# A change to a kernel

A Trainium2 kernel in Tile for eight cores. Each change is traced through the code before it is run; then its result is given, and at the end why.

## The inputs

From the reference program:

~~~python
kernel_name = 'mk_adj_ffn_d1_adj_r2_cd444f'
~~~

The reference program's inputs, by name, type and shape, before any split over the cores:

~~~text
x: bfloat16 [128, 128, 128]
adj: bfloat16 [128, 128, 128]
L0_gnn_W: bfloat16 [128, 128]
L0_gnn_b: bfloat16 [128]
L0_gnn_alpha: bfloat16 [1]
L0_ffn_gamma: bfloat16 [128]
L0_ffn_beta: bfloat16 [128]
L0_ffn_Wr: bfloat16 [128, 8]
L0_ffn_br: bfloat16 [8]
L0_ffn_W1: bfloat16 [8, 128, 256]
L0_ffn_b1: bfloat16 [8, 256]
L0_ffn_W2: bfloat16 [8, 256, 128]
L0_ffn_b2: bfloat16 [8, 128]
~~~

## The kernel

This version passes the check below.

~~~python
from contextlib import ExitStack
from concourse import bass, mybir
from concourse.kernels.custom_comms.operand import get_peer_info
from concourse.libnrt import PhysicalAddress, logical_to_physical_core_id
F32 = mybir.dt.float32
BF16 = mybir.dt.bfloat16
ALU = mybir.AluOpType
ACTF = mybir.ActivationFunctionType
ENG = mybir.EngineType
N_CORES = 8
NB = 16
P = 128
E = 8
NU = 2 * E
LN_EPS = 1e-5
FFN_EPS = 1e-5
ALPHA_MIN = 1e-10
GROUPS = ((0, 2), (2, 4), (6, 4), (10, 4), (14, 2))
LOADS = ("a0", "x0", "al", "a1", "x1", "w", "gam", "p0", "wr", "w1", "br", "a2", "x2", "w2", "b2", "p1", "p2",
         "a3", "x3", "p3", "a4", "x4", "p4")
NG = len(GROUPS)
T_FIRST = 12.0
STEP = {2: 0.45, 4: 0.68}
SLACK, HOP = 1.5, 0.2
PE_WARM = 15.5
HELP = 2
EARLY = (10.0, 3.0, 3.0, 3.0, 3.0)
WB_EARLY = (2.0, 2.0, 2.0, 2.0, 2.0)
HOLD = (-1.69, 0.39, -1.06, -6.26)
NUDGE = ()
FORCE = {}
IDLE = (6.0, 23.6)
SLOTS = {"s": 3, "h": 3, "y": 2, "hg": 20, "hw": 10}
LAT = {"pe": 0.2, "act": 0.19, "dve": 0.17, "pool": 0.1, "sp": 1.95, "ext": 0.0}
SAME = {"pe": 0.0, "act": 0.06, "dve": 0.13, "pool": 0.1, "sp": 0.0}
def input_shard_spec():
    chip = ("core_a", "core_b", "hbm")
    return {"x": (chip, None, None), "adj": (chip, None, None)}
class Task:
    def __init__(self, engs, fn, deps=(), due=None, alloc=None, free=(), at=0.0, lag=0.0):
        self.engs = engs
        self.fn, self.deps, self.due = fn, [d for d in deps if d is not None], due
        self.alloc, self.free, self.at, self.lag = alloc, free, at, lag
        self.eng = self.end = None
        self.succ = []
def plan(tasks, idle_pe):
    for t in tasks:
        for d in t.deps:
            d.succ.append(t)
    idle_from, idle_to = IDLE
    seen = {}
    def due(t):
        if t in seen:
            return seen[t]
        best = t.due if t.due is not None else 1e9
        for u in t.succ:
            cost = min(u.engs.values())
            best = min(best, due(u) - SLACK * (cost + HOP))
        seen[t] = best
        return best
    for t in tasks:
        due(t)
    for i, t in enumerate(tasks):
        seen[t] = (round(10 * seen[t]) + (NUDGE[i] if NUDGE else 0)) / 10.0
        if i in FORCE:
            t.engs = dict([list(t.engs.items())[FORCE[i] - 1]])
    left = {t: len(t.deps) for t in tasks}
    pend = [t for t in tasks if not t.deps]
    slots = dict(SLOTS)
    freed = []
    busy = {"pe": 0.0, "act": 2.5, "dve": 0.0, "pool": 3.6, "sp": 0.0}
    order, now = [], 0.0
    n_left = len(tasks)
    def ready_at(t, eng):
        r = t.at
        for d in t.deps:
            r = max(r, d.end + (SAME[eng] if d.eng == eng else LAT[d.eng]) + t.lag)
        return r
    def holds_up(t, eng):
        d = t.engs[eng]
        for u in pend:
            if u is not t and next(iter(u.engs)) == eng and seen[u] < seen[t] - HOLD[2]:
                r = ready_at(u, eng)
                if now < r < now + min(HOLD[0] * d, HOLD[1]) and seen[u] < r + HOLD[3]:
                    return True
        return False
    while n_left:
        for f in [f for f in freed if f[0] <= now]:
            slots[f[1]] += 1
            freed.remove(f)
        for eng in busy:
            if busy[eng] > now:
                continue
            cand = [t for t in pend if eng in t.engs and ready_at(t, eng) <= now
                    and (t.alloc is None or slots[t.alloc] > 0)]
            if not cand:
                if eng == "pe" and idle_from <= now < idle_to and slots["y"] > 0:
                    order.append(Task({"pe": 0.107}, idle_pe))
                    order[-1].eng = "pe"
                    busy[eng] = now + 0.107
                continue
            first = [t for t in cand if next(iter(t.engs)) == eng]
            pool = first
            if not first:
                other = [t for t in cand if busy[next(iter(t.engs))] > now + 0.05]
                pool = sorted(other, key=lambda t: seen[t])[HELP:] if eng == "pool" else other
            pool = [t for t in pool if not holds_up(t, eng)]
            if not pool:
                continue
            t = min(pool, key=lambda t: seen[t])
            pend.remove(t)
            t.eng, t.end = eng, now + t.engs[eng] * (1.625 if eng == "pe" and now < PE_WARM else 1.0)
            busy[eng] = t.end
            if t.alloc:
                slots[t.alloc] -= 1
            for p in t.free:
                freed.append((t.end + 0.2, p))
            order.append(t)
            n_left -= 1
            for u in t.succ:
                left[u] -= 1
                if not left[u]:
                    pend.append(u)
        nxt = [b for b in busy.values() if b > now] + [f[0] for f in freed if f[0] > now]
        for t in pend:
            nxt += [r for r in (ready_at(t, e) for e in t.engs) if r > now]
        now = min(nxt + ([now + 0.05] if idle_from <= now < idle_to else []))
        assert now < 500.0
    return order
def kernel(tc, ins, outs):
    nc = tc.nc
    out = outs[0]
    x, adj = ins["x"], ins["adj"]
    with ExitStack() as es:
        const = es.enter_context(tc.sbuf_pool(name="const", bufs=1))
        grp = es.enter_context(tc.sbuf_pool(name="grp", bufs=1))
        hgp = es.enter_context(tc.sbuf_pool(name="hgp", bufs=SLOTS["hg"]))
        hwp = es.enter_context(tc.sbuf_pool(name="hwp", bufs=SLOTS["hw"]))
        ps_s = es.enter_context(tc.psum_pool(name="ps_s", bufs=SLOTS["s"]))
        ps_h = es.enter_context(tc.psum_pool(name="ps_h", bufs=SLOTS["h"]))
        ps_y = es.enter_context(tc.psum_pool(name="ps_y", bufs=SLOTS["y"]))
        recv = [grp.tile([P, N_CORES - 1, B // 2, 2 * P], BF16, name=f"recv{gi}") for gi, (b0, B) in enumerate(GROUPS)]
        cc = es.enter_context(tc.collective(replica_groups=[list(range(8))], shared_outs=[r[:] for r in recv], sems=NG))
        es.enter_context(tc.manual_schedule(engines={ENG.PE, ENG.Activation, ENG.DVE, ENG.Pool, ENG.SP}))
        class G:
            pass
        gs = []
        first_due = T_FIRST
        for gi, (b0, B) in enumerate(GROUPS):
            g = G()
            g.i, g.b0, g.B, g.R, g.T = gi, b0, B, B // 2, B * P
            g.due0, g.step = first_due, STEP[B]
            first_due += NU * g.step
            def t(name, shape, dt, gi=gi):
                return grp.tile(shape, dt, name=f"{name}{gi}")
            g.a = t("a", [P, B, P], BF16)
            g.x = t("x", [P, B, P], BF16)
            g.xp = t("xp", [P, g.R, 2, P], BF16)
            g.at = t("at", [P, B, P], BF16)
            g.us = t("us", [P, B, P], BF16)
            g.dg = t("dg", [P, B, P], BF16)
            g.xb = t("xb", [P, B, P], F32)
            g.hs = t("hs", [P, B, P], BF16)
            g.x1 = t("x1", [P, B, P], F32)
            g.y = t("y", [P, B, P], BF16)
            g.yT = t("yT", [P, B * P], BF16)
            g.wT8 = t("wT8", [E, B * P], BF16)
            g.wB = t("wB", [P, E, B * P], BF16)
            g.xo = t("xo", [P, g.R, 2, P], BF16)
            for n in ("adeg", "q", "var2", "rs2", "hsum", "nm", "nm2"):
                setattr(g, n, t(n, [P, B], F32))
            g.rsd = t("rsd", [P, 2 * B], F32)
            g.dcp = t("dcp", [P, 2 * B], F32)
            g.deg = t("deg", [P, 2 * B], F32)
            g.mv = t("mv", [P, B, 2], F32)
            g.mv2 = t("mv2", [P, B, 2], F32)
            g.st = t("st", [P, B, 6], F32)
            g.st2 = t("st2", [P, B, 6], F32)
            for n in ("mx", "z", "th", "mk"):
                setattr(g, n, t(n, [P, B, E], F32))
            g.wv = t("wv", [P, B, E], BF16)
            gs.append(g)
        def load_a(g, eng):
            eng.dma_start(out=g.a[:], in_=adj[g.b0:g.b0 + g.B].rearrange("b n m -> n b m"))
        def load_x(g, eng):
            eng.dma_start(out=g.x[:], in_=x[g.b0:g.b0 + g.B].rearrange("b n f -> n b f"))
        def load_xp(g, eng):
            eng.dma_start(out=g.xp[:].rearrange("p r j f -> p r (j f)"),
                          in_=x[g.b0:g.b0 + g.B].flatten().rearrange("(r q k) -> q r k", q=P, k=2 * P))
        w_raw = const.tile([P, P], BF16, name="w_raw")
        bbc = const.tile([P, P], BF16, name="bbc")
        al = const.tile([P, 1], BF16, name="al")
        gb = const.tile([P, 2], BF16, name="gb")
        wr = const.tile([P, E], BF16, name="wr")
        br = const.tile([1, E], BF16, name="br")
        b2 = const.tile([E, P], BF16, name="b2")
        b1r = const.tile([E, 2 * P], BF16, name="b1r")
        w1 = const.tile([P, E, 2 * P], BF16, name="w1")
        w2 = const.tile([P, E, 2, P], BF16, name="w2")
        def load_c(eng, out_, in_):
            eng.dma_start(out=out_, in_=in_)
        consts = {
            "al": lambda e: load_c(e, al[:], ins["L0_gnn_alpha"][:].partition_broadcast(P)),
            "w": lambda e: load_c(e, w_raw[:], ins["L0_gnn_W"][:, :]),
            "gam": lambda e: load_c(e, gb[:, 0:1], ins["L0_ffn_gamma"][:].unsqueeze(1)),
            "wr": lambda e: load_c(e, wr[:], ins["L0_ffn_Wr"][:, :]),
            "br": lambda e: load_c(e, br[:], ins["L0_ffn_br"][:].unsqueeze(0)),
            "w1": lambda e: load_c(e, w1[:], ins["L0_ffn_W1"][:, :, :].rearrange("e d h -> d e h")),
            "w2": lambda e: load_c(e, w2[:], ins["L0_ffn_W2"][:, :, :].rearrange("e (h c) d -> h e c d", c=2)),
            "b2": lambda e: load_c(e, b2[:], ins["L0_ffn_b2"][:, :]),
        }
        took = {"al": 0.06, "w": 0.37, "gam": 0.11, "wr": 0.24, "w1": 1.56, "br": 0.05, "w2": 1.56, "b2": 0.01}
        at_of, clock = {}, 1.26
        for ld in LOADS:
            eng = nc.scalar if ld == "x0" else nc.sync
            if ld in consts:
                consts[ld](eng)
                clock += took[ld]
            else:
                g = gs[int(ld[-1])]
                {"a": load_a, "x": load_x, "p": load_xp}[ld[0]](g, eng)
                clock += (0.1 if ld[0] == "p" else 0.18) * g.B + (0.14 if ld == "x0" else 0.18 if ld == "a1" else 0.0)
            at_of[ld] = clock + 0.9
        ident = const.tile([P, P], BF16, name="ident")
        nc.gpsimd.memset(ident[:], 1.0)
        nc.gpsimd.affine_select(out=ident[:], in_=ident[:], compare_op=ALU.is_equal, fill=0.0,
                                base=0, pattern=[[-1, P]], channel_multiplier=1)
        mhalf = const.tile([P, NB], F32, name="mhalf")
        nc.gpsimd.memset(mhalf[:], -0.5)
        nc.gpsimd.dma_start(out=bbc[:], in_=ins["L0_gnn_b"][:].partition_broadcast(P))
        nc.gpsimd.dma_start(out=gb[:, 1:2], in_=ins["L0_ffn_beta"][:].unsqueeze(1))
        nc.gpsimd.dma_start(out=b1r[:], in_=ins["L0_ffn_b1"][:, :])
        ones1 = const.tile([1, P], BF16, name="ones1")
        nc.vector.memset(ones1[:], 1.0)
        onec = const.tile([P, 1], BF16, name="onec")
        nc.vector.memset(onec[:], 1.0)
        warm = const.tile([P, 1], F32, name="warm")
        nc.scalar.activation(out=warm[:], in_=onec[:], func=ACTF.Gelu_apprx_tanh)
        alf = const.tile([P, 1], F32, name="alf")
        gbf = const.tile([P, 2], F32, name="gbf")
        wT = const.tile([P, P], BF16, name="wT")
        b1c = const.tile([P, E, 2], F32, name="b1c")
        tasks = []
        eng_of = {"pe": nc.tensor, "act": nc.scalar, "dve": nc.vector, "pool": nc.gpsimd, "sp": nc.sync}
        def add(engs, fn, *deps, **kw):
            t = Task(engs, fn, deps, **kw)
            tasks.append(t)
            return t
        def evac(eng, out_ap, in_ap):
            if eng is nc.scalar:
                eng.copy(out=out_ap, in_=in_ap)
            else:
                eng.tensor_copy(out=out_ap, in_=in_ap)
        V = {"dve": 0.075}
        t_alf = add(V, lambda e: e.tensor_scalar(out=alf[:], in0=al[:], scalar1=ALPHA_MIN, scalar2=None, op0=ALU.max),
                    at=at_of["al"] + 0.1)
        box = {}
        def f(e):
            box["wt"] = ps_s.tile([P, P], BF16, name="wt_ps", tag="s")
            e.transpose(box["wt"][:], w_raw[:], ident[:])
        t_wt = add({"pe": 0.066}, f, at=at_of["w"] + 0.05, alloc="s")
        t_wT = add({"act": 0.25, "dve": 0.2}, lambda e: evac(e, wT[:], box["wt"][:]), t_wt, free=("s",))
        t_gam = add({"dve": 0.075}, lambda e: e.tensor_copy(out=gbf[:], in_=gb[:]), at=at_of["gam"] + 0.1)
        def f(e):
            b1_ps = box["b1"] = ps_s.tile([P, E, 2], F32, name="b1_ps", tag="s")
            for c in range(2):
                e.matmul(b1_ps[:, :, c], lhsT=b1r[:, c::2], rhs=ident[0:E, 0:E], start=True, stop=True)
        t_b1 = add({"pe": 0.06}, f, at=at_of["w1"], alloc="s")
        t_b1c = add({"dve": 0.09}, lambda e: e.tensor_copy(out=b1c[:], in_=box["b1"][:]), t_b1, free=("s",))
        def stage1(g, ta, tx, txp):
            B, R = g.B, g.R
            k = B / 4.0
            cold = 0.066
            def f(e):
                g.at_ps = ps_s.tile([P, B, P], BF16, name="at_ps", tag="s")
                for b in range(B):
                    e.transpose(g.at_ps[:, b, :], g.a[:, b, :], ident[:])
            t_at = add({"pe": B * cold}, f, at=ta, alloc="s")
            t_ate = add({"act": 0.05 + 0.43 * k, "dve": 0.06 + 0.27 * k}, lambda e: evac(e, g.at[:], g.at_ps[:]), t_at,
                        free=("s",))
            def f(e):
                g.deg_ps = ps_s.tile([P, 2 * B], F32, name="deg_ps", tag="s")
                for b in range(B):
                    e.matmul(g.deg_ps[:, b:b + 1], lhsT=g.at[:, b, :], rhs=onec[:], start=True, stop=True)
                for b in range(B):
                    e.matmul(g.deg_ps[:, B + b:B + b + 1], lhsT=g.at[:, b - b % 2:b - b % 2 + 2, b % 2::2], rhs=onec[:],
                             start=True, stop=True)
            t_dg = add({"pe": 0.022 * 2 * B}, f, t_ate, alloc="s")
            t_dc = add({"dve": 0.085}, lambda e: e.tensor_copy(out=g.dcp[:], in_=g.deg_ps[:]), t_dg, free=("s",))
            t_deg = add(V, lambda e: e.scalar_tensor_tensor(out=g.deg[:], in0=g.dcp[:], scalar=0.0, in1=g.dcp[:],
                                                            op0=ALU.is_equal, op1=ALU.add), t_dc)
            t_bn = [add({"dve": 0.2}, lambda e, b=b: e.bn_stats(out=g.st[:, b, :], in_=g.x[:, b, :]), at=tx)
                    for b in range(B)]
            t_mv = [add(V, lambda e, b=b: e.bn_aggr(out=g.mv[:, b, :], in_=g.st[:, b, :]), t_bn[b]) for b in range(B)]
            t_ad = add({"dve": 0.13}, lambda e: e.tensor_scalar(out=g.adeg[:], in0=g.deg[:, :B], scalar1=alf[:],
                                                                scalar2=None, op0=ALU.mult), t_deg, t_alf)
            if g.i < 2:
                t_q = add(V, lambda e: e.scalar_tensor_tensor(out=g.q[:], in0=g.mv[:, :, 1], scalar=LN_EPS,
                                                              in1=g.deg[:, :B], op0=ALU.add, op1=ALU.mult), t_deg, *t_mv)
                t_rs = add({"pool": 0.34 + 0.16 * B}, lambda e: e.tensor_tensor(
                    out=g.rsd[:, :B], in0=g.q[:], in1=mhalf[:, :B], op=ALU.pow), t_q)
                t_d = add({"pool": 0.34 + 0.16 * B}, lambda e: e.tensor_tensor(
                    out=g.rsd[:, B:], in0=g.deg[:, B:], in1=mhalf[:, :B], op=ALU.pow), t_deg)
            else:
                t_q = add(V, lambda e: e.scalar_tensor_tensor(
                    out=g.deg[:, :B], in0=g.mv[:, :, 1], scalar=LN_EPS, in1=g.deg[:, :B], op0=ALU.add, op1=ALU.mult), t_ad,
                    *t_mv)
                t_rs = t_d = add({"pool": 0.34 + 0.16 * 2 * B}, lambda e: e.tensor_tensor(
                    out=g.rsd[:], in0=g.deg[:], in1=mhalf[:, :2 * B], op=ALU.pow), t_q)
            t_dia = add({"pool": 0.15 + 0.11 * B}, lambda e: e.affine_select(
                out=g.dg[:], in_=g.adeg[:].unsqueeze(2).to_broadcast([P, B, P]), compare_op=ALU.is_equal, fill=0.0, base=0,
                pattern=[[0, B], [-1, P]], channel_multiplier=1), t_ad)
            t_xb = add({"pool": 0.27 * B, "dve": 0.06 + 0.135 * B}, lambda e: e.tensor_tensor(
                out=g.xb[:], in0=g.xp[:].rearrange("p r j f -> p (r j) f"),
                in1=bbc[:].unsqueeze(1).to_broadcast([P, B, P]), op=ALU.add), at=txp)
            t_un = add(V, lambda e: e.scalar_tensor_tensor(out=g.nm[:], in0=g.mv[:, :, 0], scalar=-1.0, in1=g.rsd[:, :B],
                                                           op0=ALU.mult, op1=ALU.mult), t_rs, *t_mv)
            def norm(out_, in_, scale, bias, dve, *deps):
                def f(e):
                    if e is nc.scalar:
                        e.activation(out=out_, in_=in_, func=ACTF.Identity, scale=scale, bias=bias)
                    else:
                        e.tensor_scalar(out=out_, in0=in_, scalar1=scale, scalar2=bias, op0=ALU.mult, op1=ALU.add)
                return add({"dve": dve, "act": 0.387}, f, *deps)
            t_us = [norm(g.us[:, b, :], g.x[:, b, :], g.rsd[:, b:b + 1], g.nm[:, b:b + 1], 0.223, t_un) for b in range(B)]
            def f(e):
                g.h_ps = ps_s.tile([P, R, 2, 2, 64], F32, name="h_ps", tag="s")
                for b in range(B):
                    e.matmul(g.h_ps[:, b // 2, :, b % 2, :], lhsT=g.us[:, b, :], rhs=g.at[:, b, :].rearrange("p (m j) -> p j m", j=2),
                             start=True, stop=False)
                    e.matmul(g.h_ps[:, b // 2, :, b % 2, :], lhsT=g.us[:, b, :], rhs=g.dg[:, b, :].rearrange("p (m j) -> p j m", j=2),
                             start=False, stop=True)
            t_h = add({"pe": 2 * B * cold}, f, t_dia, t_ate, *t_us, alloc="s")
            t_hs = add({"act": 0.05 + 0.43 * k, "dve": 0.06 + 0.54 * k}, lambda e: evac(
                e, g.hs[:], g.h_ps[:].rearrange("p r j c m -> p (r j) (c m)")), t_h, free=("s",))
            def f(e):
                g.o_ps = ps_s.tile([P, B, P], F32, name="o_ps", tag="s")
                for b in range(B):
                    e.matmul(g.o_ps[:, b, :], lhsT=g.hs[:, b, :], rhs=wT[:], start=True, stop=True)
            t_o = add({"pe": B * cold}, f, t_hs, t_wT, alloc="s")
            t_x1 = [add({"dve": 0.263}, lambda e, b=b: e.scalar_tensor_tensor(
                out=g.x1[:, b, :], in0=g.o_ps[:, b, :], scalar=g.rsd[:, B + b:B + b + 1], in1=g.xb[:, b, :], op0=ALU.mult,
                op1=ALU.add), t_o, t_xb, t_d, free=("s",) if b == B - 1 else ()) for b in range(B)]
            for p, q in zip(t_x1, t_x1[1:]):
                q.deps.append(p)
            t_bn2 = [add({"dve": 0.2}, lambda e, b=b: e.bn_stats(out=g.st2[:, b, :], in_=g.x1[:, b, :]), t_x1[b])
                     for b in range(B)]
            t_mv2 = [add(V, lambda e, b=b: e.bn_aggr(out=g.mv2[:, b, :], in_=g.st2[:, b, :]), t_bn2[b]) for b in range(B)]
            t_v2 = add(V, lambda e: e.tensor_scalar(out=g.var2[:], in0=g.mv2[:, :, 1], scalar1=1.0 + FFN_EPS,
                                                    scalar2=LN_EPS * FFN_EPS, op0=ALU.mult, op1=ALU.add), *t_mv2)
            t_rs2 = add({"pool": 0.34 + 0.16 * B}, lambda e: e.tensor_tensor(out=g.rs2[:], in0=g.var2[:],
                                                                            in1=mhalf[:, :B], op=ALU.pow), t_v2)
            t_nm = add(V, lambda e: e.scalar_tensor_tensor(out=g.nm2[:], in0=g.mv2[:, :, 0], scalar=-1.0, in1=g.rs2[:],
                                                           op0=ALU.mult, op1=ALU.mult), t_rs2, *t_mv2)
            t_y = [norm(g.y[:, b, :], g.x1[:, b, :], g.rs2[:, b:b + 1], g.nm2[:, b:b + 1], 0.256, t_nm) for b in range(B)]
            def f(e):
                g.yt_ps = ps_s.tile([P, B, P], BF16, name="yt_ps", tag="s")
                for b in range(B):
                    e.transpose(g.yt_ps[:, b, :], g.y[:, b, :], ident[:])
            t_yt = add({"pe": B * cold}, f, *t_y, alloc="s")
            def f(e):
                o_, i_ = g.yT[:].rearrange("p (b n) -> p b n", b=B), g.yt_ps[:]
                if e is nc.scalar:
                    e.activation(out=o_, in_=i_, func=ACTF.Identity, scale=gbf[:, 0:1], bias=gbf[:, 1:2])
                else:
                    e.tensor_scalar(out=o_, in0=i_, scalar1=gbf[:, 0:1], scalar2=gbf[:, 1:2], op0=ALU.mult, op1=ALU.add)
            g.t_yT = add({"act": 0.28 + 0.43 * k, "dve": 0.09 + 0.54 * k}, f, t_yt, t_gam, free=("s",),
                         due=g.due0 - EARLY[g.i])
            def f(e):
                g.l_ps = ps_s.tile([P, B, E], F32, name="l_ps", tag="s")
                e.matmul(g.l_ps[:], lhsT=ones1[:], rhs=br[:].unsqueeze(1).to_broadcast([1, B, E]), start=True, stop=False,
                         skip_group_check=True)
                for b in range(B):
                    e.matmul(g.l_ps[:, b, :], lhsT=g.yT[:, b * P:(b + 1) * P], rhs=wr[:], start=False, stop=(b == B - 1),
                             skip_group_check=True)
            t_l = add({"pe": 0.025 * B + 0.025}, f, g.t_yT, at=at_of["br"], alloc="s")
            t_mx = [add(V, lambda e, b=b: e.max(out=g.mx[:, b, :], in_=g.l_ps[:, b, :]), t_l) for b in range(B)]
            t_hsum = add(V, lambda e: e.tensor_add(out=g.hsum[:], in0=g.mx[:, :, 0], in1=g.mx[:, :, 1]), *t_mx)
            t_mk = add({"dve": 0.1}, lambda e: e.tensor_tensor(
                out=g.mk[:], in0=g.l_ps[:], in1=g.mx[:, :, 1:2].to_broadcast([P, B, E]), op=ALU.is_ge), *t_mx)
            t_z = add({"dve": 0.1}, lambda e: e.scalar_tensor_tensor(
                out=g.z[:], in0=g.l_ps[:], scalar=2.0, in1=g.hsum[:].unsqueeze(2).to_broadcast([P, B, E]), op0=ALU.mult,
                op1=ALU.subtract), t_hsum, t_mk, free=("s",))
            t_th = add({"act": 0.12}, lambda e: e.activation(out=g.th[:], in_=g.z[:], func=ACTF.Tanh, scale=0.5), t_z)
            t_wv = add({"dve": 0.1}, lambda e: e.scalar_tensor_tensor(out=g.wv[:], in0=g.th[:], scalar=1.0, in1=g.mk[:],
                                                                      op0=ALU.add, op1=ALU.mult), t_th, t_mk)
            def f(e):
                g.w_ps = ps_s.tile([E, B, P], F32, name="w_ps", tag="s")
                for b in range(B):
                    e.matmul(g.w_ps[:, b, :], lhsT=g.wv[:, b, :], rhs=ident[:], start=True, stop=True)
            t_wt8 = add({"pe": B * cold}, f, t_wv, alloc="s")
            def f(e):
                o_ = g.wT8[:].rearrange("e (b n) -> e b n", b=B)
                if e is nc.scalar:
                    e.activation(out=o_, in_=g.w_ps[:], func=ACTF.Copy, scale=0.5)
                else:
                    e.tensor_scalar(out=o_, in0=g.w_ps[:], scalar1=0.5, scalar2=None, op0=ALU.mult)
            g.t_w8 = add({"act": 0.1 + 0.43 * k, "dve": 0.06 + 0.54 * k}, f, t_wt8, free=("s",))
            g.t_wB = [add({"sp": 0.55}, lambda e, i=i: e.dma_start(
                out=g.wB[:, i, :], in_=g.wT8[i:i + 1, :].unsqueeze(1).to_broadcast([1, P, g.T])), g.t_w8,
                due=g.due0 + 2 * i * g.step - 1.5 - WB_EARLY[g.i]) for i in range(E)]
        def unit(g, u, init):
            due = g.due0 + g.step * u
            k = g.T / 512.0
            o = {}
            def f(e):
                o["h"] = ps_h.tile([P, g.T], F32, name="h_ps", tag="h")
                e.matmul(o["h"][:], lhsT=w1[:, u // 2, u % 2::2], rhs=g.yT[:], start=True, stop=True)
            t_up = add({"pe": 0.265 * k}, f, g.t_yT, at=at_of["w1"], alloc="h", due=due + 0.4)
            def f(e):
                o["hg"] = hgp.tile([P, g.T], BF16, name="hg", tag="hg")
                e.activation(out=o["hg"][:], in_=o["h"][:], func=ACTF.Gelu_apprx_tanh, bias=b1c[:, u // 2, u % 2:u % 2 + 1])
            t_g = add({"act": 0.145 + 0.427 * k}, f, t_up, t_b1c, alloc="hg", free=("h",), due=due + 1.0)
            def f(e):
                o["hw"] = hwp.tile([P, g.T], BF16, name="hw", tag="hw")
                e.tensor_tensor(out=o["hw"][:], in0=o["hg"][:], in1=g.wB[:, u // 2, :], op=ALU.mult)
            t_w = add({"dve": 0.069 + 0.266 * k, "pool": 0.143 + 0.964 * k}, f, t_g, g.t_wB[u // 2], alloc="hw", free=("hg",),
                      due=due + 2.0)
            def f(e):
                g.n_down += 1
                for b in range(g.B):
                    e.matmul(g.y_ps[:, b, :], lhsT=o["hw"][:, b * P:(b + 1) * P], rhs=w2[:, u // 2, u % 2, :],
                             start=False, stop=(g.n_down == NU), skip_group_check=True)
            downs[g.i].append(add({"pe": 0.265 * k}, f, t_w, init, at=at_of["w2"], free=("hw",), due=due + 2.6))
        downs = [[] for _ in gs]
        def moe(g):
            def f(e):
                g.y_ps = ps_y.tile([P, g.B, P], F32, name="y_ps", tag="y")
                for b in range(g.B):
                    e.matmul(g.y_ps[:, b, :], lhsT=g.wT8[:, b * P:(b + 1) * P], rhs=b2[:], start=(b == 0),
                             stop=False, skip_group_check=True)
            t = add({"pe": 0.066 * g.B}, f, g.t_w8, at=at_of["b2"], alloc="y", due=g.due0 + 1.5)
            g.n_down = 0
            for u in range(NU):
                unit(g, u, t)
            t_xo = add({"dve": 0.06 + 0.135 * g.B}, lambda e: e.tensor_tensor(
                out=g.xo[:].rearrange("p r j f -> p (r j) f"), in0=g.y_ps[:], in1=g.x1[:], op=ALU.add), *downs[g.i], free=("y",),
                due=g.due0 + g.step * NU + 3)
            t_s = add({"pool": 0.3}, lambda e: send(g), t_xo, due=g.due0 + g.step * NU + 8)
            add({"sp": 0.5}, lambda e: own(g), t_xo, gs[g.i - 1].t_out if g.i == NG - 1 else None, due=g.due0 + g.step * NU + 9)
            g.t_out = add({"sp": 0.25 + 0.4 * g.R}, lambda e: drain(g), t_s, gs[g.i - 1].t_out if g.i else None,
                          lag=2.2 if g.i >= NG - 2 else 4.0, due=g.due0 + g.step * NU + 14)
        def out_view(r0, r1, g):
            v = out[r0 * NB:r1 * NB].rearrange("(k b) n f -> k b n f", b=NB)[:, g.b0:g.b0 + g.B]
            return v.rearrange("k (r c) (m j) f -> k r (c m) (j f)", c=2, j=2).rearrange("k r q z -> q k r z")
        def root_of(arm):
            rank = arm.logical % 8
            return rank, PhysicalAddress.from_phys(logical_to_physical_core_id(arm.logical - rank, arm.pa.node_id))
        def send(g):
            for arm in tc.SwitchCoreId([ENG.Pool], n=128):
                rank, root = root_of(arm)
                if rank:
                    peer = get_peer_info(arm.pa, root)
                    cc.remote_dma(recv[g.i][:, rank - 1], g.xo[:].rearrange("p r j f -> p r (j f)"),
                                  remote_sem=cc.sems[g.i], pid=peer.peer_pid,
                                  routing_id=peer.peer_routing_id, dma_engine_mask=peer.peer_dma_mask)
        def own(g):
            for arm in tc.SwitchCoreId([ENG.SP], n=128):
                if root_of(arm)[0] == 0:
                    nc.sync.dma_start(out=out_view(0, 1, g)[:, 0], in_=g.xo[:].rearrange("p r j f -> p r (j f)"))
        def drain(g):
            for arm in tc.SwitchCoreId([ENG.Pool, ENG.SP], n=128):
                rank, root = root_of(arm)
                if rank == 0:
                    total = 0
                    cc.wait_entry_barrier(synchronizes=[recv[g.i][:]])
                    for r in range(1, 8):
                        src = PhysicalAddress.from_phys(logical_to_physical_core_id(arm.logical + r, arm.pa.node_id))
                        total += bin(get_peer_info(src, root).peer_dma_mask).count("1")
                    cc.wait_inc(cc.sems[g.i], total, acquire=[recv[g.i][:]])
                    for r in range(g.R):
                        nc.sync.dma_start(out=out_view(1, 8, g)[:, :, r], in_=recv[g.i][:, :, r])
        for g in gs:
            stage1(g, *(at_of[f"{k}{g.i}"] for k in "axp"))
        for g in gs:
            moe(g)
        def spin(e):
            if "spin" not in box:
                box["spin"] = ps_y.tile([P, P], F32, name="spin_ps", tag="y")
            e.matmul(box["spin"][:], lhsT=ident[:], rhs=ident[:], start=True, stop=True)
        for t in plan(tasks, spin):
            t.fn(eng_of[t.eng])
~~~

## The check

Each version is built for the chip and then run in the instruction-level simulator with its race detector on. The run must end, and the outputs must be finite and agree with the reference within bounds. A version can fail by a data race, a semaphore race, a deadlock, NaN or inf, wrong values, a read of memory that it has not written, or a refusal by the build. The simulator fills memory that was never written with NaN and refuses most reads of bytes that still belong to an earlier tile. Tile gives a tile its slot at its first write; tiles of one tag take their slots in the order in which the code first writes them, while other ready work may be reordered; a deadlock over slots is found when the kernel is built.

## Change 1, to the kernel above

~~~diff
--- before.py
+++ after.py
@@ -16,20 +16,20 @@
 FFN_EPS = 1e-5
 ALPHA_MIN = 1e-10
 GROUPS = ((0, 2), (2, 4), (6, 4), (10, 4), (14, 2))
-LOADS = ("a0", "x0", "al", "a1", "x1", "w", "gam", "p0", "wr", "w1", "br", "a2", "x2", "w2", "b2", "p1", "p2",
-         "a3", "x3", "p3", "a4", "x4", "p4")
+LOADS = ("a0", "x0", "al", "a1", "x1", "w", "gam", "p0", "wr", "br", "a2", "x2", "w1", "p1", "a3", "x3", "w2", "b2",
+         "p2", "p3", "a4", "x4", "p4")
 NG = len(GROUPS)
 T_FIRST = 12.0
 STEP = {2: 0.45, 4: 0.68}
 SLACK, HOP = 1.5, 0.2
 PE_WARM = 15.5
-HELP = 2
+HELP = 1
 EARLY = (10.0, 3.0, 3.0, 3.0, 3.0)
 WB_EARLY = (2.0, 2.0, 2.0, 2.0, 2.0)
-HOLD = (-1.69, 0.39, -1.06, -6.26)
+HOLD = (-11.37, 0.29, -0.52, -11.82)
 NUDGE = ()
 FORCE = {}
-IDLE = (6.0, 23.6)
+IDLE = (6.0, 35.9)
 SLOTS = {"s": 3, "h": 3, "y": 2, "hg": 20, "hw": 10}
 LAT = {"pe": 0.2, "act": 0.19, "dve": 0.17, "pool": 0.1, "sp": 1.95, "ext": 0.0}
 SAME = {"pe": 0.0, "act": 0.06, "dve": 0.13, "pool": 0.1, "sp": 0.0}
@@ -94,7 +94,7 @@
             cand = [t for t in pend if eng in t.engs and ready_at(t, eng) <= now
                     and (t.alloc is None or slots[t.alloc] > 0)]
             if not cand:
-                if eng == "pe" and idle_from <= now < idle_to and slots["y"] > 0:
+                if eng == "pe" and idle_from <= now < idle_to:
                     order.append(Task({"pe": 0.107}, idle_pe))
                     order[-1].eng = "pe"
                     busy[eng] = now + 0.107
@@ -113,6 +113,8 @@
             busy[eng] = t.end
             if t.alloc:
                 slots[t.alloc] -= 1
+                if not slots["y"]:
+                    idle_to = 0.0
             for p in t.free:
                 freed.append((t.end + 0.2, p))
             order.append(t)
@@ -192,7 +194,8 @@
         al = const.tile([P, 1], BF16, name="al")
         gb = const.tile([P, 2], BF16, name="gb")
         wr = const.tile([P, E], BF16, name="wr")
-        br = const.tile([1, E], BF16, name="br")
+        br = const.tile([P, E], BF16, name="br")
+        brs = const.tile([P, E], BF16, name="brs")
         b2 = const.tile([E, P], BF16, name="b2")
         b1r = const.tile([E, 2 * P], BF16, name="b1r")
         w1 = const.tile([P, E, 2 * P], BF16, name="w1")
@@ -204,7 +207,7 @@
             "w": lambda e: load_c(e, w_raw[:], ins["L0_gnn_W"][:, :]),
             "gam": lambda e: load_c(e, gb[:, 0:1], ins["L0_ffn_gamma"][:].unsqueeze(1)),
             "wr": lambda e: load_c(e, wr[:], ins["L0_ffn_Wr"][:, :]),
-            "br": lambda e: load_c(e, br[:], ins["L0_ffn_br"][:].unsqueeze(0)),
+            "br": lambda e: load_c(e, br[:], ins["L0_ffn_br"][:].partition_broadcast(P)),
             "w1": lambda e: load_c(e, w1[:], ins["L0_ffn_W1"][:, :, :].rearrange("e d h -> d e h")),
             "w2": lambda e: load_c(e, w2[:], ins["L0_ffn_W2"][:, :, :].rearrange("e (h c) d -> h e c d", c=2)),
             "b2": lambda e: load_c(e, b2[:], ins["L0_ffn_b2"][:, :]),
@@ -230,7 +233,7 @@
         nc.gpsimd.dma_start(out=bbc[:], in_=ins["L0_gnn_b"][:].partition_broadcast(P))
         nc.gpsimd.dma_start(out=gb[:, 1:2], in_=ins["L0_ffn_beta"][:].unsqueeze(1))
         nc.gpsimd.dma_start(out=b1r[:], in_=ins["L0_ffn_b1"][:, :])
-        ones1 = const.tile([1, P], BF16, name="ones1")
+        ones1 = const.tile([P, P], BF16, name="ones1")
         nc.vector.memset(ones1[:], 1.0)
         onec = const.tile([P, 1], BF16, name="onec")
         nc.vector.memset(onec[:], 1.0)
@@ -267,6 +270,8 @@
                 e.matmul(b1_ps[:, :, c], lhsT=b1r[:, c::2], rhs=ident[0:E, 0:E], start=True, stop=True)
         t_b1 = add({"pe": 0.06}, f, at=at_of["w1"], alloc="s")
         t_b1c = add({"dve": 0.09}, lambda e: e.tensor_copy(out=b1c[:], in_=box["b1"][:]), t_b1, free=("s",))
+        t_brs = add({"dve": 0.075}, lambda e: e.tensor_scalar(out=brs[:], in0=br[:], scalar1=1.0 / P, scalar2=None, op0=ALU.mult),
+                    at=at_of["br"])
         def stage1(g, ta, tx, txp):
             B, R = g.B, g.R
             k = B / 4.0
@@ -285,7 +290,7 @@
                 for b in range(B):
                     e.matmul(g.deg_ps[:, B + b:B + b + 1], lhsT=g.at[:, b - b % 2:b - b % 2 + 2, b % 2::2], rhs=onec[:],
                              start=True, stop=True)
-            t_dg = add({"pe": 0.022 * 2 * B}, f, t_ate, alloc="s")
+            t_dg = add({"pe": 0.024 * 2 * B}, f, t_ate, alloc="s")
             t_dc = add({"dve": 0.085}, lambda e: e.tensor_copy(out=g.dcp[:], in_=g.deg_ps[:]), t_dg, free=("s",))
             t_deg = add(V, lambda e: e.scalar_tensor_tensor(out=g.deg[:], in0=g.dcp[:], scalar=0.0, in1=g.dcp[:],
                                                             op0=ALU.is_equal, op1=ALU.add), t_dc)
@@ -368,12 +373,12 @@
                          due=g.due0 - EARLY[g.i])
             def f(e):
                 g.l_ps = ps_s.tile([P, B, E], F32, name="l_ps", tag="s")
-                e.matmul(g.l_ps[:], lhsT=ones1[:], rhs=br[:].unsqueeze(1).to_broadcast([1, B, E]), start=True, stop=False,
+                e.matmul(g.l_ps[:], lhsT=ones1[:], rhs=brs[:].unsqueeze(1).to_broadcast([P, B, E]), start=True, stop=False,
                          skip_group_check=True)
                 for b in range(B):
                     e.matmul(g.l_ps[:, b, :], lhsT=g.yT[:, b * P:(b + 1) * P], rhs=wr[:], start=False, stop=(b == B - 1),
                              skip_group_check=True)
-            t_l = add({"pe": 0.025 * B + 0.025}, f, g.t_yT, at=at_of["br"], alloc="s")
+            t_l = add({"pe": 0.025 * B + 0.03}, f, g.t_yT, t_brs, alloc="s")
             t_mx = [add(V, lambda e, b=b: e.max(out=g.mx[:, b, :], in_=g.l_ps[:, b, :]), t_l) for b in range(B)]
             t_hsum = add(V, lambda e: e.tensor_add(out=g.hsum[:], in0=g.mx[:, :, 0], in1=g.mx[:, :, 1]), *t_mx)
             t_mk = add({"dve": 0.1}, lambda e: e.tensor_tensor(
@@ -437,8 +442,7 @@
                 out=g.xo[:].rearrange("p r j f -> p (r j) f"), in0=g.y_ps[:], in1=g.x1[:], op=ALU.add), *downs[g.i], free=("y",),
                 due=g.due0 + g.step * NU + 3)
             t_s = add({"pool": 0.3}, lambda e: send(g), t_xo, due=g.due0 + g.step * NU + 8)
-            add({"sp": 0.5}, lambda e: own(g), t_xo, gs[g.i - 1].t_out if g.i == NG - 1 else None, due=g.due0 + g.step * NU + 9)
-            g.t_out = add({"sp": 0.25 + 0.4 * g.R}, lambda e: drain(g), t_s, gs[g.i - 1].t_out if g.i else None,
+            g.t_out = add({"sp": 0.65 + 0.4 * g.R}, lambda e: drain(g), t_s, t_xo, gs[g.i - 1].t_out if g.i else None,
                           lag=2.2 if g.i >= NG - 2 else 4.0, due=g.due0 + g.step * NU + 14)
         def out_view(r0, r1, g):
             v = out[r0 * NB:r1 * NB].rearrange("(k b) n f -> k b n f", b=NB)[:, g.b0:g.b0 + g.B]
@@ -454,10 +458,6 @@
                     cc.remote_dma(recv[g.i][:, rank - 1], g.xo[:].rearrange("p r j f -> p r (j f)"),
                                   remote_sem=cc.sems[g.i], pid=peer.peer_pid,
                                   routing_id=peer.peer_routing_id, dma_engine_mask=peer.peer_dma_mask)
-        def own(g):
-            for arm in tc.SwitchCoreId([ENG.SP], n=128):
-                if root_of(arm)[0] == 0:
-                    nc.sync.dma_start(out=out_view(0, 1, g)[:, 0], in_=g.xo[:].rearrange("p r j f -> p r (j f)"))
         def drain(g):
             for arm in tc.SwitchCoreId([ENG.Pool, ENG.SP], n=128):
                 rank, root = root_of(arm)
@@ -467,9 +467,13 @@
                     for r in range(1, 8):
                         src = PhysicalAddress.from_phys(logical_to_physical_core_id(arm.logical + r, arm.pa.node_id))
                         total += bin(get_peer_info(src, root).peer_dma_mask).count("1")
+                    if g.i == NG - 1:
+                        nc.sync.dma_start(out=out_view(0, 1, g)[:, 0], in_=g.xo[:].rearrange("p r j f -> p r (j f)"))
                     cc.wait_inc(cc.sems[g.i], total, acquire=[recv[g.i][:]])
                     for r in range(g.R):
                         nc.sync.dma_start(out=out_view(1, 8, g)[:, :, r], in_=recv[g.i][:, :, r])
+                    if g.i < NG - 1:
+                        nc.sync.dma_start(out=out_view(0, 1, g)[:, 0], in_=g.xo[:].rearrange("p r j f -> p r (j f)"))
         for g in gs:
             stage1(g, *(at_of[f"{k}{g.i}"] for k in "axp"))
         for g in gs:
~~~

### Trace

1. Hunks in the diff's order.
- `LOADS` permuted, which alters the SP load order and several `at_of` values.
- `HELP`, `HOLD`, `IDLE`: planner constants.
- The idle guard loses `slots["y"] > 0`. In exchange `idle_to = 0.0` is set once `slots["y"]` reaches zero. This touches PSUM tag "y", two banks.
- `br` becomes [P, E]; new `brs` [P, E] bf16; the `br` load uses `partition_broadcast(P)`.
- `ones1` becomes [P, P].
- New DVE task `t_brs` writes `brs`.
- `t_dg` cost changes.
- The bias matmul contracts over 128 rows; `t_l` gains `t_brs` and drops `at`.
- Task `own` is removed. Its DMA moves into `drain`, before `wait_inc` for the last group and after the recv stores otherwise.

2. Load order: is any load lost? The new tuple has a0..a4, x0..x4, p0..p4 (15) and al, w, gam, wr, br, w1, w2, b2 (8), 23 names as before. All the DMAs are written before the first task is traced, so each reader follows its writer. The clock runs 1.26, 1.62 (a0), 2.12 (x0), 2.18 (al), 3.08 (a1), 3.80 (x1), 4.17, 4.28, 4.48 (p0), 4.72, 4.77 (br), 5.49, 6.21, 7.77 (w1), 8.17, 8.89, 9.61, 11.17 (w2), 11.18 (b2). These times steer only `ready_at`; Tile draws the true waits from the tiles.

3. `HOLD`: does it make the planner stall? The test is `now < r < now + min(HOLD[0] * d, HOLD[1])`. With -11.37 and d > 0 the minimum is negative, so no r fits. The old -1.69 did likewise. `holds_up` is always False.

4. `HELP = 1` gives Pool more of the waiting DVE work. Tasks that name Pool are `t_rs`, `t_d`, `t_dia`, `t_xb`, `t_rs2`, `t_w` and `t_s`. Only `t_w` lists dve first, and it reads `hg` and `wB` and writes `hw`, all SBUF. PSUM is closed to Pool, as the Trainium skill's PSUM page states, and no task with a PSUM operand carries a "pool" key.

5. Spin tile against the y slots. `box["spin"]` is made once and written by each spin, so it lives until the last spin in the trace. Two slots exist: could three tiles be live at once?
- First trips: from t = 6.0 PE idles, spin takes one bank and `slots["y"]` stays 2.
- `y_ps` of group 0 is allocated: count 1, the other bank. Spins may go on.
- Group 1 allocates: the count is 0 and `idle_to = 0.0` runs in the same pass. No later spin can enter `order`, since the condition needs `now < idle_to`.
- So the third tile's first write comes behind the last spin on PE, and the release depends only on earlier PE instructions.
- If group 0 were freed before group 1 allocates, the count would go 1, 2, 1, with spin and group 1 live, and group 2 would take it to 0. Again two at most.

The dangerous case would be a spin after zero and a refill. The old guard looked only at the current count; the new one latches. `idle_to` is a plain local of `plan`, assigned in its own loop, so the name resolves. The `nxt` term reads the same local. The longer 35.9 therefore cannot revive the tile.

6. Does the spin harm another tile's accumulation? It uses start=True on its own bank, and two live tiles never share one. Group 1's `y_ps` reuses a bank whose bits are set, but its first matmul has `start=(b == 0)`, which clears the whole bank, per the skill's zero-region rule. The later b and the down projections then overwrite or add correctly.

7. Can the reshuffled plan run out of slots? Tag "s": each tile's reader needs no second "s" tile before it frees. `o_ps` waits on SBUF tasks only, and `l_ps` is freed by `t_z`, which depends on `t_mk` and `t_hsum`, hence on all readers. A slot is handed out only after the freeing task is in `order`, so trace order is sound. Tag "hw" has 10: a cycle would take, for example, ten products of group 2 while groups 0 and 1 still lack some, since y2 waits on a slot of group 0 or 1. Selection takes the smallest due, and group 2 products are due over 15 units later than group 0's. A hang there would need group 0's `wB` to be very late; `w2` and `b2` arrive near 12, so nothing suggests it. The full plan cannot be run by hand.

8. Router bias. `br` [P, 8] holds the bias in each partition; `L0_ffn_br` is [E], and `al` is loaded by the same method. `t_brs` on DVE multiplies by 1/128 into bf16: a power of two, exact for normal values. The matmul has lhsT `ones1` [128, 128] and rhs [128, B, 8] with a zero step; K = 128 on both sides, output [128, B, 8], at most 32 fp32 columns. The sum of 128 copies of br/128 in fp32 gives br. `memset(ones1[:], 1.0)` covers all 128 rows. `brs` is written wholly by `t_brs`, and `t_l` depends on it, so the write is traced first. `wr` has its load upfront.

9. The accumulation group in `l_ps`: the start matmul covers all B*E columns, and the per-b matmuls add. Nothing there moved.

10. Space: `brs` adds 16 bytes a partition before padding, and `ones1` still occupies 256. Growth is small.

11. `own` folded into `drain`. Who reads `g.xo`? `send` on Pool and the DMA on SP; the writer is `t_xo` on DVE, a dependency of `t_s` and directly of `t_out`. So the write precedes both in the trace. `drain` enters with engines Pool and SP, and the moved DMA is under `rank == 0`, the same condition as `own` had. Both branches `g.i == NG - 1` and `g.i < NG - 1` are complementary: groups 0 to 3 store after the recv rows, group 4 before the wait. Each stores once.

12. Destinations: `out_view(0, 1, g)` covers batches of row block 0, `out_view(1, 8, g)` blocks 1 to 7; they do not overlap, whatever the DMA order. The source `xo` is never rewritten.

13. Waits that went with `own`: its dependency on the previous `t_out` for the last group survives in `t_out`. Did `own` serve any semaphore? On the root `cc.sems[g.i]` is raised only by `remote_dma`, and `total` is unchanged.

14. Could the root hang? It blocks at `wait_inc` for group g; peers reach `send` of g without waiting for the root's outputs, and each core traces `send(g)` before `drain(g)`. `wait_entry_barrier` keeps its place ahead of `wait_inc`. Its internals are not printed. For its data the last own DMA between them needs only DVE work already traced.

15. Weighing: no fault stands. The riskiest new access is the spin write while y tiles come and go, closed by `if not slots["y"]: idle_to = 0.0`. Next is the read of `xo` in `drain`, closed by `t_s, t_xo` in its deps. The residual risk is an unseen slot cycle in the new plan. The forecast is a pass.

Verdict before the run: it passes the check (chance of passing: 88 in 100).

### Result

The version passed the check.

## Why change 1 passed

A near version deadlocked:

~~~text
concourse.bass_interp.DeadlockException: Deadlock detected!
Tile y_ps_862 (needed by I-863, InstMatmult from kernel.py::430) is waiting for a slot of tag 'y' of pool 'ps_y' (bufs=2); all of that tag's slots are held by spin_ps_392, y_ps_678.
If the tiles on a line above must be live at the same time, raise bufs= for their tag or give some of them another tag.
Core 0, ins I-864, InstMatmult from kernel.py::430 deadlocked waiting for instruction I-863, InstMatmult from kernel.py::430 to start in instruction I-864
Core 0, ins I-865, InstMatmult from kernel.py::430 deadlocked waiting for instruction I-864, InstMatmult from kernel.py::430 to start in instruction I-865
[cut]
~~~

From that version to this one (the hunks that bear on the fault; 9 others are left out):

~~~diff
--- before.py
+++ after.py
@@ -27,8 +27,8 @@
 EARLY = (10.0, 3.0, 3.0, 3.0, 3.0)
 WB_EARLY = (2.0, 2.0, 2.0, 2.0, 2.0)
-HOLD = (0.43, -1.37, -4.05, -3.06)
+HOLD = (-11.37, 0.29, -0.52, -11.82)
 NUDGE = ()
 FORCE = {}
-IDLE = (6.0, 65.2)
+IDLE = (6.0, 35.9)
 SLOTS = {"s": 3, "h": 3, "y": 2, "hg": 20, "hw": 10}
 LAT = {"pe": 0.2, "act": 0.19, "dve": 0.17, "pool": 0.1, "sp": 1.95, "ext": 0.0}
@@ -95,5 +95,5 @@
                     and (t.alloc is None or slots[t.alloc] > 0)]
             if not cand:
-                if eng == "pe" and idle_from <= now < idle_to and slots["y"] > 0:
+                if eng == "pe" and idle_from <= now < idle_to:
                     order.append(Task({"pe": 0.107}, idle_pe))
                     order[-1].eng = "pe"
@@ -114,4 +114,6 @@
             if t.alloc:
                 slots[t.alloc] -= 1
+                if not slots["y"]:
+                    idle_to = 0.0
             for p in t.free:
                 freed.append((t.end + 0.2, p))
~~~

The easiest place to break is tag 'y': two slots, shared by the accumulators and one spin tile that `if "spin" not in box` makes once. Its slot stays held until the last spin in the trace.

The near version allowed a spin whenever `slots["y"] > 0`, up to 65.2. The planner does not count the spin tile. After two accumulators its count is 0, but a `free=("y",)` raises it again and spins resume. An accumulator already traced may need the spin's slot, while the last spin stands behind it on PE. The message shows this: y_ps_862 waits, with the slots held by spin_ps_392 and y_ps_678. Which groups the two accumulators serve is not printed; likely groups 0 and 1.

This version latches. `if not slots["y"]:` sets `idle_to = 0.0` the first time both counted slots are taken, so no spin follows the second concurrent accumulator and the spin slot can be released by earlier PE work. The deciding rule comes from the message: all slots of a tag held means the next tile waits. The release at the last accessor comes from the Tile description.

The starting kernel had the near version's guard; its `IDLE` end of 23.6 likely stopped spins before a slot came back. The planned times were not run by hand.

The trace in hindsight. The forecast was right, and step 5 decided it: the latch against a refilled count.

Step 7's "due over 15 units later" holds when products of the same unit number are compared, not for every pair. Its argument needs group 0's last product against group 2's first: their own due values are 12 + 0.45·15 + 2 = 20.75 and 30.08 + 2 = 32.08, a gap of 11.33, so the margin was overstated.

Step 14 is false in "It blocks at `wait_inc`". That call only declares the count; the later reads of `recv` named in `acquire=` wait for it. The conclusion of no hang stands.

Step 7's dismissal of an "hw" cycle was a guess, and step 14 left the barrier's internals unseen. The pass settles both doubts for this plan: the slot cycle at the build, the barrier in the simulator, not on a chip.

To carry over. When a planner inserts filler writes to one long-lived tile, check that no filler can be traced after the allocation that needs its slot, including after a slot counter has gone back up; a test of the current count does not show this.
